# A change to a kernel

A Trainium2 kernel in raw Bass. Each change is traced through the code before it is run; then its result is given, and at the end why.

## The inputs

The reference program's inputs, by name, type and shape:

~~~text
L0_attn_a_x: float32 [2, 1024, 128]
L0_attn_a_Wq: float32 [128, 128]
L0_attn_a_bq: float32 [128]
L0_attn_a_Wk: float32 [128, 128]
L0_attn_a_bk: float32 [128]
L0_attn_a_Wv: float32 [128, 128]
L0_attn_a_bv: float32 [128]
L0_attn_a_Wo: float32 [128, 128]
L0_attn_a_bo: float32 [128]
L0_attn_b_Wq: float32 [128, 128]
L0_attn_b_bq: float32 [128]
L0_attn_b_Wk: float32 [128, 128]
L0_attn_b_bk: float32 [128]
L0_attn_b_Wv: float32 [128, 128]
L0_attn_b_bv: float32 [128]
L0_attn_b_Wo: float32 [128, 128]
L0_attn_b_bo: float32 [128]
L0_ffn_gate_w: float32 [64, 128]
L0_ffn_gate_bias: float32 [64]
L0_ffn_eg_w: float32 [64, 64, 128]
L0_ffn_eu_w: float32 [64, 64, 128]
L0_ffn_ed_w: float32 [64, 128, 64]
L0_ffn_sg_w: float32 [128, 128]
L0_ffn_su_w: float32 [128, 128]
L0_ffn_sd_w: float32 [128, 128]
~~~

## The kernel

This version passes the check below. Parts that the changes do not touch are left out, as marked.

~~~python
from contextlib import ExitStack
import concourse.bass as bass
from concourse import mybir
F32 = mybir.dt.float32
BF16 = mybir.dt.bfloat16
F16 = mybir.dt.float16
I32 = mybir.dt.int32
U32 = mybir.dt.uint32
ACT = mybir.ActivationFunctionType
ALU = mybir.AluOpType
AX = mybir.AxisListType
P = 128
B, S, C = 2, 1024, 128
NT = B * S // P
TB = S // P
H, HD = 16, 8
HG = 4
G = H // HG
NG = B * G
CH = 512
NC = B * S // CH
SLOTS = 6
# ... lines 23 to 32 left out
WIN = 32
# ... lines 34 to 39 left out
def semaphore(nc, env, name):
    env.semaphores.append(nc.alloc_semaphore(name))
    return env.semaphores[-1]
def end_of_layer(nc, env, keep=0):
    nc.clear_and_free_semaphores(env.semaphores[keep:])
    nc.all_engine_barrier()
    env.semaphores = env.semaphores[:keep]
# ... lines 47 to 54 left out
def attend_full(nc, env, tag):
# ... lines 56 to 61 left out
    with ExitStack() as ctx:
        sb = lambda n, s, d: ctx.enter_context(nc.sbuf_tensor(f"{tag}_{n}", s, d))
        ps = lambda n, s, d: ctx.enter_context(nc.psum_tensor(f"{tag}_{n}", s, d))
        sem = lambda n: semaphore(nc, env, f"{tag}_{n}")
        qs, ks, vg, loaded = env.qs, env.ks, env.vg, env.loaded
# ... lines 67 to 81 left out
        weights = env.weights
        bank = sc
# ... lines 84 to 87 left out
        n1 = norm_buffers(nc, ctx, env, tag + "ln", (tiles(raw[0]), raw[1]))
        q1 = route_buffers(nc, ctx, env, tag + "rt", (
            tiles(raw[4][:, 0:CH]), tiles(raw[4][:, CH:2 * CH]),
            *(tiles(raw[3][:, i * CH // 2:(i + 1) * CH // 2].bitcast(BF16)) for i in range(4))))
        send = env.sends[0]
        dispatch_semaphores(nc, env, tag + "ds", send)
        n2 = env.second
# ... lines 95 to 175 left out
            def cut_max(n):
                pool.wait_ge(m_step, 5 * n + 1)
                if n:
                    pool.wait_ge(turned, n)
                pool.tensor_copy(mparts[:, 0, :], m1[:, :]).then_inc(m_step, 1)
                pool.wait_ge(m_step, 5 * n + 2)
                pool.tensor_tensor(m2[:, :], m1[:, :], mparts[:, 0, :], ALU.subtract).then_inc(m_step, 1)
                pool.wait_ge(m_step, 5 * n + 3)
                pool.tensor_copy(mparts[:, 1, :], m2[:, :]).then_inc(m_step, 1)
                pool.wait_ge(m_step, 5 * n + 4)
                pool.tensor_tensor(mparts[:, 2, :], m2[:, :], mparts[:, 1, :], ALU.subtract).then_inc(m_step, 1)
# ... lines 187 to 215 left out
        def _(pe):
# ... lines 217 to 263 left out
            beside, before = first_batch(), second_batch()
# ... lines 265 to 280 left out
            def stage(r, k, nxt, nxt2):
                n = r * 3 + k
                pe.wait_ge(v_ready, n + 1)
                for s in range(STEPS):
# ... lines 285 to 304 left out
                    if in_tail(n, s):
                        next(beside, None)
            stages(stage)
            rest_of(beside)
# ... lines 309 to 317 stand in the diff
                    act.wait_ge(max_ready, n * MAX_IN)
                act.copy(mt[:, :], turn_bank(n)).then_inc(m_copied, 1)
# ... lines 320 to 342 left out
            for jp in range(PAIR):
                act.wait_ge(loaded[0], LOADS)
                act.mul(minus[0][jp], ks[0][:, jp, 0:CH], -1.0).then_inc(minus_ready, 1)
            before = qkv_scalar(act, env, v2, bank2, 1)
# ... lines 347 to 355 left out
            def stage(r, k, nxt, nxt2):
                n = r * 3 + k
                for s in range(STEPS):
# ... lines 359 to 364 stand in the diff
                        if s < STEPS - 1:
                            exponential(n, s + 1, pr)
                        elif nxt:
# ... lines 368 to 377 left out
        def _(dve):
# ... lines 379 to 402 left out
            before = qkv_vector(dve, env, v2, bank2, 1, lows=False)
# ... lines 404 to 429 left out
def attend_banded(nc, env, tag):
# ... lines 431 to 437 left out
    with ExitStack() as ctx:
        sb = lambda n, s, d: ctx.enter_context(nc.sbuf_tensor(f"{tag}_{n}", s, d))
        ps = lambda n, s, d: ctx.enter_context(nc.psum_tensor(f"{tag}_{n}", s, d))
        sem = lambda n: semaphore(nc, env, f"{tag}_{n}")
        qs, ks, vg, loaded = env.qs, env.ks, env.vg, env.loaded
# ... lines 443 to 450 left out
        bank = [ps(f"side{i}", [P, CH], F32) for i in range(2)]
        turn = pv[0][:, :].bitcast(BF16)
        (v_ready, sc_done, red_done, m_step, turned, m_copied, max_ready,
         st_done, exp_done, pv_done, u_out) = map(sem, (
            "v_ready", "sc_done", "red_done", "m_step", "turned", "m_copied",
            "max_ready", "st_done", "exp_done", "pv_done", "u_out"))
        n2, v2 = norm_buffers(nc, ctx, env, tag + "qln"), qkv_buffers(nc, ctx, env, tag + "qkv")
        o, q1 = out_buffers(nc, ctx, env, tag + "o"), route_buffers(nc, ctx, env, tag + "rt")
# ... lines 459 to 464 stand in the diff
        def stages(stage):
            for n in range(NG):
                stage(n // 3, n % 3, n + 1 < NG, n + 2 < NG)
        def score_blocks(s, k, nxt, nxt2):
# ... lines 469 to 493 left out
        def _(pool):
# ... lines 495 to 498 left out
            def cut_max(n, k):
                m = halves(m1[k][:, :, :].rearrange("p j t -> p (j t)"))
                pool.wait_ge(red_done, FREE_SC + (n + 1) * 2 * STEPS)
                if n:
                    pool.wait_ge(turned, n)
                pool.tensor_copy(mparts[:, :, 0, :], m).then_inc(m_step, 1)
                pool.wait_ge(m_step, 4 * n + 1)
                pool.tensor_tensor(halves(m2[:, :]), m, mparts[:, :, 0, :], ALU.subtract).then_inc(m_step, 1)
                pool.wait_ge(m_step, 4 * n + 2)
                pool.tensor_copy(mparts[:, :, 1, :], halves(m2[:, :])).then_inc(m_step, 1)
# ... lines 509 to 515 stand in the diff
                    pool.wait_ge(v2.v_out, 2)
                if nxt:
# ... lines 518 to 527 stand in the diff
            rest_of(route_gpsimd(pool, env, n1, q1, send, 0))
        @block.tensor
        def _(pe):
            def scores(n, k, qt, pr):
                first = 0 if qt else WIN
# ... lines 533 to 551 left out
            def turn_max(n):
                pe.wait_ge(m_step, 4 * n + 4)
                if n:
                    pe.wait_ge(u_out, ONE + 2 * n - 1)
# ... lines 556 to 561 stand in the diff
                pe.wait_ge(v2.v_out, 2)
                yield from out_by_tiles_tensor(pe, env, o, bank, 0)
                yield from norm_of_batch_tensor(pe, env, n1, bank)
                yield from route_tensor(pe, env, n1, q1, bank)
                yield from dispatch_tensor(pe, env, q1, send, bank)
            second, first = second_batch(), first_batch()
            pe.sem_inc(st_done, ONE)
            pe.sem_inc(pv_done, ONE)
            for n in range(2):
                pe.wait_ge(loaded[n], LOADS)
# ... lines 572 to 615 left out
        def _(act):
            act.sem_inc(exp_done, FREE_ST)
            act.sem_inc(u_out, ONE)
            def copy_max(n):
                act.wait_ge(turned, n + 1)
                if n:
# ... lines 622 to 627 stand in the diff
                    act.wait_ge(v2.low_ready, 2 * i + 2)
                    act.wait_ge(v2.mid_ready, 2 * i + 2)
                    for g in range(G):
                        act.dma_start(env.stack[i, G + g].rearrange("s r t -> r s t"),
                                      v2.part[32 * g:32 * g + 32, i, :, :]).then_inc(env.stored[1], 16)
# ... lines 633 to 637 left out
            second, first = second_batch(), first_batch()
# ... lines 639 to 663 left out
            rest_of(first)
        @block.vector
# ... lines 666 to 671 stand in the diff
                yield from out_by_tiles_vector(dve, env, o, bank, 0)
                dve.wait_ge(o.x_ready, TB)
                yield from norm_of_batch_vector(dve, env, n1, 0)
                yield from route_vector(dve, env, n1, q1, send)
                yield from dispatch_vector(dve, env, q1, send, bank)
            second, first = second_batch(), first_batch()
            def reduce_tile(n, k, qt, beside=None):
                first = 0 if qt else WIN
# ... lines 680 to 710 left out
def start(nc, env, d):
    env.loaded = [semaphore(nc, env, f"A_loaded{i}") for i in range(3)]
    env.stored = [semaphore(nc, env, f"A_stored{b}") for b in range(B)]
    with ExitStack() as ctx:
        sem = lambda n: semaphore(nc, env, f"start_{n}")
        x_in, x1_in, projections_in, loaded, made, ones_set, keys_set, biased, first_stored = map(sem, (
            "x_in", "x1_in", "projections_in", "loaded", "made", "ones_set", "keys_set", "biased", "first_stored"))
        bank = side_banks(nc, ctx, "start")
        n, v = norm_buffers(nc, ctx, env, "startln"), qkv_buffers(nc, ctx, env, "startqkv")
        second = env.second = norm_buffers(nc, ctx, env, "startln2", (
# ... lines 721 to 848 left out
def use_projections(env, a):
    env.wqk, env.bqk, env.wv, env.bv = a.wqk, a.bqk, a.wv, a.bv
def use_output(env, a):
    env.wo, env.bo = a.wo, a.bo
def banded_attention(nc, env, tag, held):
    env.stored = [semaphore(nc, env, f"{tag}_stored{b}") for b in range(B)]
    attend_banded(nc, env, tag + "att")
    end_of_layer(nc, env, held)
E, GROUPS, TOPG, TOPK = 64, 8, 4, 6
# ... lines 858 to 864 left out
CUT_RING = 3
# ... lines 866 to 868 left out
def splitter(nc, ctx, env, d):
    sb = lambda n, s, t: ctx.enter_context(nc.sbuf_tensor(f"split_{n}", s, t))
    sem = lambda n: semaphore(nc, env, f"split_{n}")
    w = Env()
    w.raw = [sb(f"raw{q}", [P, PIECE, P], F32) for q in range(len(PIECES))]
    w.cut = [sb(f"cut{i}", [P, PIECE, 2, P], F16) for i in range(CUT_RING)]
    w.top = sb("top", [P, len(PIECES)], F32)
    w.alltop = sb("alltop", [P, len(PIECES)], F32)
    w.pow2 = sb("pow2", [P, 3], F32)
    w.scale = sb("scale", [P, 3], F32)
    w.raw_in = [sem(f"raw_in{q}") for q in range(len(PIECES))]
    w.stored = [sem(f"stored{i}") for i in range(CUT_RING)]
    w.topped, w.reduced, w.step, w.scaled, w.high, w.low = map(sem, ("topped", "reduced", "step", "scaled", "high", "low"))
    w.sources = [d[n].rearrange("p (j c) -> p j c", c=P) for n in ("wg", "wu", "wd")]
    return w
# ... lines 884 to 901 left out
        cut, stored = w.cut[q % CUT_RING], w.stored[q % CUT_RING]
# ... lines 903 to 953 left out
def side_banks(nc, ctx, tag):
    return [ctx.enter_context(nc.psum_tensor(f"{tag}_side{i}", [P, CH], F32)) for i in range(3)]
def rest_of(parts):
    for _ in parts:
        pass
def out_buffers(nc, ctx, env, tag, xb=None):
    sb = lambda n, s: ctx.enter_context(nc.sbuf_tensor(f"{tag}_{n}", s, F32))
# ... lines 961 to 964 left out
    o.ut_done, o.rden_ready, o.att_ready, o.at_done, o.attT_ready, o.out_done, o.xb_ready, o.x_ready = (
        semaphore(nc, env, f"{tag}_{n}") for n in (
            "ut_done", "rden_ready", "att_ready", "at_done", "attT_ready", "out_done", "xb_ready", "x_ready"))
    return o
ROUNDS_OUT = TB // 2
OUT_SLOTS, NORM_SLOTS, ROUTE_SLOTS = 3 * ROUNDS_OUT + 1, 14, 30
SHORT_NORM, SHORT_ROUTE = 7, 20
def out_tensor(pe, env, o, bank, b):
    def turn(i):
        for h in range(2):
            t = 2 * i + h
            if i:
                pe.wait_ge(o.att_ready, t - 1)
            for g in range(G):
                mm = pe.transpose(bank[h][:, g * P:(g + 1) * P], env.u[:, G * b + g, t * P:(t + 1) * P], env.ident[:, :])
            mm.then_inc(o.ut_done, 1)
    def turn_back(i):
        pe.wait_ge(o.att_ready, 2 * i + 2)
        if i:
            pe.wait_ge(o.x_ready, i)
        for h in range(2):
            mm = pe.transpose(bank[2][:, h * P:(h + 1) * P], o.att[:, h, :], env.ident[:, :])
        mm.then_inc(o.at_done, 1)
    def project(i):
        pe.wait_ge(o.attT_ready, i + 1)
        for h in range(2):
            mm = pe.matmul(bank[2][:, (2 + h) * P:(3 + h) * P], o.attT[:, h, :], env.wo[:, :], start=True, stop=True)
        mm.then_inc(o.out_done, 1)
    for i in range(ROUNDS_OUT):
        if i:
            project(i - 1)
        turn(i)
        yield
        yield
        turn_back(i)
        yield
    project(ROUNDS_OUT - 1)
    yield
def out_scalar(act, env, o, bank, b):
    for i in range(ROUNDS_OUT):
        yield
        yield
        act.wait_ge(o.at_done, i + 1)
        if i:
            act.wait_ge(o.out_done, i)
        act.copy(o.attT[:, :, :].rearrange("p a c -> p (a c)"), bank[2][:, 0:2 * P]).then_inc(o.attT_ready, 1)
        yield
    yield
def out_vector(dve, env, o, bank, b, copies=False):
# ... lines 1014 to 1112 left out
def norm_buffers(nc, ctx, env, tag, tiles=None):
    sb = lambda n, s: ctx.enter_context(nc.sbuf_tensor(f"{tag}_{n}", s, F32))
# ... lines 1115 to 1118 left out
    n.step, n.var_ready, n.root_ready, n.xn_ready, n.turned, n.copied = (semaphore(nc, env, f"{tag}_{x}") for x in (
        "step", "var_ready", "root_ready", "xn_ready", "turned", "copied"))
    return n
def norm_of_batch_vector(dve, env, n, b, bank=None):
# ... lines 1123 to 1156 left out
    for _ in range(6):
# ... lines 1158 to 1161 left out
    for _ in range(NORM_SLOTS - 6):
        yield
def norm_of_batch_scalar(act, env, n, bank, slots=NORM_SLOTS):
    for _ in range(slots - 2):
        yield
    for c in range(2):
        act.wait_ge(n.turned, c + 1)
        act.copy(n.xnT[:, c * CH:(c + 1) * CH], bank[c][:, :]).then_inc(n.copied, 1)
        yield
def norm_of_batch_tensor(pe, env, n, bank, slots=NORM_SLOTS):
    for _ in range(slots - 2):
        yield
    for c in range(2):
        for t in range(4 * c, 4 * c + 4):
            pe.wait_ge(n.xn_ready, t + 1)
            mm = pe.transpose(bank[c][:, (t % 4) * P:(t % 4 + 1) * P], n.xn[:, t, :], env.ident[:, :])
        mm.then_inc(n.turned, 1)
        yield
def route_buffers(nc, ctx, env, tag, tiles=None):
    sb = lambda n, s, t=F32: ctx.enter_context(nc.sbuf_tensor(f"{tag}_{n}", s, t))
# ... lines 1182 to 1185 left out
    q.lg_done, q.sig_ready, q.step, q.masked_ready, q.inv_ready, q.weighted_ready, q.kept = (
        semaphore(nc, env, f"{tag}_{n}") for n in (
            "lg_done", "sig_ready", "step", "masked_ready", "inv_ready", "weighted_ready", "kept"))
# ... lines 1189 to 1197 left out
def route_tensor(pe, env, n, q, bank, slots=ROUTE_SLOTS):
    for c in range(2):
        yield
        pe.wait_ge(n.copied, c + 1 if len(bank) == 3 else 2)
        for t in range(4 * c, 4 * c + 4):
            mm = pe.matmul(bank[-1][:, t * E:(t + 1) * E], n.xnT[:, t * P:(t + 1) * P], env.gate[:, :], start=True, stop=True)
        mm.then_inc(q.lg_done, 1)
    for _ in range(slots - 2):
        yield
def route_scalar(act, env, n, q, bank, b, copies=True, slots=ROUTE_SLOTS):
    for c in range(2):
        cs = slice(b * S + c * CH, b * S + (c + 1) * CH)
        if copies:
            if c == 0:
                act.wait_ge(n.copied, 2)
            act.copy(env.xh[:, cs], n.xnT[:, c * CH:(c + 1) * CH]).then_inc(env.xh_ready[b], 1)
        yield
    act.wait_ge(q.lg_done, 2)
    act.activation(q.sc[:, :, :], bank[-1][:, :].rearrange("p (t e) -> p t e", t=TB), ACT.Tanh,
                   scale=0.5).then_inc(q.sig_ready, 1)
    for _ in range(slots - 2):
        yield
# ... lines 1220 to 1231 left out
    for _ in range(14):
# ... lines 1233 to 1310 left out
def send_buffers(nc, ctx, tag, row=None):
    sb = lambda n, s, t=F32: ctx.enter_context(nc.sbuf_tensor(f"{tag}_{n}", s, t))
    send = Env()
    send.row = sb("row", [P, TB, 2 * C], F16) if row is None else row
    send.place, send.weighted = sb("place", [P, TB, E]), sb("weighted", [P, TB, E])
    send.top, send.index, send.weight = sb("top", [P, TB, 8]), sb("index", [P, TB, 8], I32), sb("weight", [P, TB, 8])
    send.count, send.blocks, send.ends = sb("count", [P, E], I32), sb("blocks", [P, E]), sb("ends", [P, E])
    send.base, send.below, send.under = sb("base", [P, E], BF16), sb("below", [P, 1]), sb("under", [P, E])
    send.row_f, send.expert = sb("row_f", [1, P]), sb("expert", [1, P], I32)
    return send
def dispatch_semaphores(nc, env, tag, send):
    (send.high_ready, send.low_ready, send.counted, send.step, send.base_ready, send.ranked, send.below_ready,
     send.turned, send.place_ready, send.index_ready, send.expert_ready) = (semaphore(nc, env, f"{tag}_{n}") for n in (
        "high_ready", "low_ready", "counted", "step", "base_ready", "ranked", "below_ready", "turned", "place_ready",
        "index_ready", "expert_ready"))
def dispatch_tensor(pe, env, q, send, bank):
    keep = q.of_experts.keep
    places = bank[0][:, :].rearrange("p (t e) -> p t e", t=TB)
    pe.wait_ge(q.kept, 1)
    for t in range(TB):
        mm = pe.matmul(bank[1][:, 0:E], env.ones[:, :], keep[:, t, :], start=t == 0, stop=t == TB - 1)
    mm.then_inc(send.counted, 1)
    pe.matmul(places, env.before[:, :], keep[:, :, :], start=True, stop=False, skip_group_check=True)
    for t in range(TB - 1):
        pe.matmul(places[:, t + 1:TB, :], env.ones[:, :], keep[:, t:t + 1, :].to_broadcast([P, TB - 1 - t, E]),
                  start=False, stop=False, skip_group_check=True)
    yield
    pe.wait_ge(send.base_ready, 1)
    pe.matmul(places, env.ones[:, :], send.base[:, :].rearrange("p (o e) -> p o e", o=1).to_broadcast([P, TB, E]),
              start=False, stop=True, skip_group_check=True).then_inc(send.ranked, 1)
    yield
    pe.wait_ge(send.below_ready, 1)
    pe.matmul(bank[1][0:1, E:E + P], send.below[:, :], env.ident[:, :], start=True, stop=True).then_inc(send.turned, 1)
    yield
def dispatch_vector(dve, env, q, send, bank):
    steps = [0]
    def done(ins):
# ... lines 1348 to 1358 left out
    dve.tensor_reduce(send.below[:, :], send.under[:, :], AX.X, ALU.add).then_inc(send.below_ready, 1)
    yield
    dve.wait_ge(send.ranked, 1)
    dve.scalar_tensor_tensor(send.place[:, :, :], bank[0][:, :].rearrange("p (t e) -> p t e", t=TB), 1.0,
                             q.of_experts.keep[:, :, :], ALU.add, ALU.mult).then_inc(send.place_ready, 1)
# ... lines 1364 to 1368 left out
    dve.tensor_scalar(send.index[:, :, :], send.top[:, :, :], 1.0, None, ALU.subtract).then_inc(send.index_ready, 1)
    yield
    dve.wait_ge(send.turned, 1)
    done(dve.tensor_scalar(send.row_f[:, :], bank[1][0:1, E:E + P], float(E - 1), 256.0, ALU.min, ALU.mult))
    dve.tensor_copy(send.expert[:, :], send.row_f[:, :]).then_inc(send.expert_ready, 1)
# ... lines 1374 to 1381 stand in the diff
    for t in range(TB):
        for k in range(SLOTS):
            pool.indirect_dma_start(env.slots_in[b], bass.IndirectOffsetOnAxis(
                ap=send.index[:, t, k:k + 1].bitcast(U32), axis=0), send.row[:, t, :], None).then_inc(env.scattered[b], 16)
            yield
def qkv_buffers(nc, ctx, env, tag, tiles=None):
    sb = lambda n, s, t: ctx.enter_context(nc.sbuf_tensor(f"{tag}_{n}", s, t))
    v = Env()
    v.rest, v.part = tiles or (sb("rest", [P, 3, CH], F32), sb("part", [P, 2, 3, S], BF16))
    v.mm_done, v.high_ready, v.rest_ready, v.mid_ready, v.low_ready, v.v_done, v.v_out = (
        semaphore(nc, env, f"{tag}_{x}") for x in (
# ... lines 1393 to 1433 left out
def store_stacks(sp, env, v, b, which=(0, 1), first_stored=None):
# ... lines 1435 to 1441 left out
def qkv_vector(dve, env, v, bank, b, lows=True):
# ... lines 1443 to 1479 left out
def qkv_gpsimd(pool, env, v, b):
    for k, (i, c) in enumerate(QK):
        pool.wait_ge(v.rest_ready, k + 1)
        pool.wait_ge(v.mid_ready, k + 1)
# ... lines 1484 to 1492 stand in the diff
        sb = lambda n, s, t: ctx.enter_context(nc.sbuf_tensor(f"{tag}_{n}", s, t))
        ps = lambda n, s, t: ctx.enter_context(nc.psum_tensor(f"{tag}_{n}", s, t))
        sem = lambda n: semaphore(nc, env, f"{tag}_{n}")
        spare = [env.queries[:, i, :, :].rearrange("p j t -> p (j t)") for i in range(3)]
        first, shared_w = sb("first", [P, E * 2 * P], F16), sb("shared", [P, 6, P], F16)
        second = env.u[:, :, :].rearrange("p n t -> p (n t)").bitcast(F16)
# ... lines 1499 to 1503 left out
        rows_out = [env.vn[:, 2 * i:2 * i + 2, :, :].rearrange("p n t c -> p (n t c)") for i in range(OUT_RING)]
        rows_back = [sb(f"rows_back{i}", [P, SLOTS, C], F32) for i in range(BACK_RING)]
# ... lines 1506 to 1511 left out
        bank = side_banks(nc, ctx, tag)
        flip = [bank[i][:, :].bitcast(F16)[:, 0:CH] for i in range(2)]
        (first_in, second_in, shared_in, gu_done, sil_ready, hid_ready, high_ready, low_ready, flipped, turned_ready,
         y_done, y_out) = map(sem, ("first_in", "second_in", "shared_in", "gu_done", "sil_ready", "hid_ready", "high_ready",
                                    "low_ready", "flipped", "turned_ready", "y_done", "y_out"))
        (s_gate, s_up, s_sil, s_hid, s_high, s_low, s_down, s_added, ident_ready, extracted, combine_step, combined,
         out_done) = map(sem, ("s_gate", "s_up", "s_sil", "s_hid", "s_high", "s_low", "s_down", "s_added", "ident_ready",
                               "extracted", "combine_step", "combined", "out_done"))
        rows_loaded = [sem(f"rows_loaded{i}") for i in range(X_RING)]
        stored = [sem(f"rows_stored{i}") for i in range(OUT_RING)]
        gathered = [sem(f"gathered{i}") for i in range(BACK_RING)]
# ... lines 1523 to 1529 stand in the diff
                env.xhl[:, :, :].rearrange("p a t -> p (a t)")[:, 0:6 * CH].bitcast(F32).rearrange("p (i c) -> p i c", i=3),
                env.queries[:, :, :, :].rearrange("p i j t -> p (i j t)").rearrange("p (w s t) -> p w s t", w=2, s=3)))
        block = ctx.enter_context(nc.Block())
        stores_before = lambda i, r: len(range(r, i, OUT_RING))
        @block.sync
        def _(sp):
            def load_quad(i):
                b, g = i // QUADS, i % QUADS
                if g == 0:
                    sp.wait_ge(env.scattered[b], ALL_SENT)
                if i >= X_RING:
# ... lines 1541 to 1551 stand in the diff
                                 env.first_d[:, 0:SHARED, i, HALF * h:HALF * h + HALF]).then_inc(shared_in, 16)
            sp.dma_start(shared_w[:, 4:6, :].rearrange("p a c -> p (a c)"), env.shared_d).then_inc(shared_in, 16)
            sp.dma_start(first[:, :], env.first_d[:, SHARED:ROWS, :, :].rearrange("p e i c -> p (e i c)")).then_inc(first_in, 16)
            pairs = env.second_d.rearrange("p j e c -> p (j e c)")
# ... lines 1556 to 1566 stand in the diff
                    sp.wait_ge(combined, 4 * c + 4)
                    sp.dma_start(rows[:, 4 * c:4 * c + 4, :], env.x[:, 4 * c:4 * c + 4, :]).then_inc(out_done, 16)
                sp.wait_ge(out_done, 16 * NC)
            else:
                store_stacks(sp, env, v2, 0)
                sp.wait_ge(env.stored[0], STORES)
# ... lines 1573 to 1575 left out
        def _(pe):
# ... lines 1577 to 1611 left out
            def down(i):
# ... lines 1613 to 1615 left out
                if i >= 2:
                    pe.wait_ge(y_out, i - 1)
# ... lines 1618 to 1622 left out
                mm.then_inc(y_done, 1)
            def shared(c):
                b, cs = c // 2, slice(c * CH, (c + 1) * CH)
                if c == 0:
                    pe.wait_ge(shared_in, 16 * 5)
                if c % 2 == 0:
                    pe.wait_ge(env.xh_ready[b], 2)
                    pe.wait_ge(env.xl_ready[b], 2)
                if c:
                    pe.wait_ge(s_hid, c)
                for i, done in enumerate((s_gate, s_up)):
                    high, low = shared_w[:, 2 * i, :], shared_w[:, 2 * i + 1, :]
# ... lines 1635 to 1641 stand in the diff
                    pe.wait_ge(s_added, c - 1)
                for t in range(4):
                    to, rows = y[c % 2][:, t * P:(t + 1) * P], slice(t * P, (t + 1) * P)
                    pe.matmul(to, shared_high[c % 2][:, rows], shared_w[:, 4, :], start=True, stop=False)
# ... lines 1646 to 1660 stand in the diff
            pe.wait_ge(s_added, NC)
            for i in range(N + 3):
                if i < N:
# ... lines 1664 to 1672 left out
        def _(act):
# ... lines 1674 to 1679 left out
            def high_part(i):
# ... lines 1681 to 1683 left out
                act.copy(parts[i % 2][:, :, 0, :], hid[i % 2][:, :, :]).then_inc(high_ready, 1)
            def copy_turned(i):
                act.wait_ge(flipped, i + 1)
# ... lines 1687 to 1713 stand in the diff
        @block.vector
        def _(dve):
            steps = [0]
            def gate_times_up(i):
# ... lines 1718 to 1721 left out
                dve.scalar_tensor_tensor(hid[i % 2][:, :, :], gu[i % 2][:, :].rearrange("p (j g c) -> p j g c", j=4, g=2)[:, :, 1, :],
                                         env.unscale[:, 5:6], sil[i % 2][:, :, :], ALU.mult, ALU.mult).then_inc(hid_ready, 1)
            def low_part(i):
                dve.wait_ge(high_ready, i + 1)
# ... lines 1726 to 1736 stand in the diff
                    dve.wait_ge(extracted, TB * SLOTS * b + i)
# ... lines 1738 to 1753 stand in the diff
                if c:
                    dve.wait_ge(s_high, c)
# ... lines 1756 to 1821 stand in the diff
            rest_of(norm_of_batch_gpsimd(pool, env, n1))
            for _ in range(12):
                next(rows)
# ... lines 1825 to 1839 stand in the diff
        sb = lambda n, s, t: ctx.enter_context(nc.sbuf_tensor(n, s, t))
        env.semaphores = []
        env.x = sb("x_res", [P, NT, C], F32)
        env.ident = sb("ident", [P, P], F32)
        env.ident16 = sb("ident16", [P, P], BF16)
        env.masks = [sb(f"mask{i}", [P, 2 * BAND], BF16) for i in range(2)]
        env.gate = sb("gate_w", [P, E], F32)
        env.gate_bias = sb("gate_b", [P, E], F32)
        env.fresh = sb("fresh", [P, TB, E], BF16)
        env.fresh_groups = sb("fresh_g", [P, TB, GROUPS], BF16)
        env.minus_half = sb("minus_half", [P, TB], F32)
# ... lines 1851 to 1864 left out
        b_loaded = [ctx.enter_context(nc.semaphore(f"B_loaded{i}")) for i in range(3)]
        env.sp_passed, env.pool_passed = (ctx.enter_context(nc.semaphore(n)) for n in ("sp_passed", "pool_passed"))
        env.zeroed = ctx.enter_context(nc.semaphore("zeroed"))
# ... lines 1868 to 1876 left out
        env.first_d = nc.dram_tensor("first", [P, ROWS, 2, P], F16).ap()
        env.second_d = nc.dram_tensor("second", [P, E // 2, 2, 2 * P], F16).ap()
# ... lines 1879 to 1905 stand in the diff
    d = {"x": get("attn_a_x")}
# ... lines 1907 to 1935 left out
~~~

## The check

Each version is built for the chip and then run in the instruction-level simulator with its race detector on. The run must end, and the outputs must be finite and agree with the reference within bounds. A version can fail by a data race, a semaphore race, a deadlock, NaN or inf, wrong values, a read of memory that it has not written, or a refusal by the build. The simulator fills memory that was never written with NaN and refuses most reads of bytes that still belong to an earlier tile.

## Change 1, to the kernel above

~~~diff
--- before.py
+++ after.py
@@ -309,9 +309,12 @@
         @block.scalar
         def _(act):
             act.sem_inc(exp_done, FREE)
-            for rows in env.slots_in:
-                act.dma_start(rows.rearrange("(p a) c -> p a c", p=P),
-                              env.zero[:, :].rearrange("p (a c) -> p a c", a=1).to_broadcast([P, BLOCKS, 2 * C])).then_inc(env.zeroed, 16)
+            def zero_rows(part):
+                b, i = part // (ZERO_PARTS // B), part % (ZERO_PARTS // B)
+                many = B * BLOCKS // ZERO_PARTS
+                act.dma_start(env.slots_in[b][i * many * P:(i + 1) * many * P, :].rearrange("(p a) c -> p a c", p=P),
+                              env.zero[:, :].rearrange("p (a c) -> p a c", a=1).to_broadcast([P, many, 2 * C])
+                              ).then_inc(env.zeroed, 16)
             def copy_max(n, k):
                 act.wait_ge(turned, n + 1)
                 if n:
@@ -359,6 +362,8 @@
                     act.wait_ge(pv_done, ONE + n * STEPS + s)
                     if s == TB:
                         sums_out(n, 0)
+                    if n and s in (3, 11):
+                        zero_rows(2 * (n - 1) + (s > TB))
                     for off, kk, blk in score_blocks(s, k, nxt, nxt2):
                         above(n + off, blk)
                     for pr in range(2):
@@ -459,6 +464,10 @@
         n1 = norm_buffers(nc, ctx, env, tag + "ln", (n2.xn, n2.xnT))
         send = env.sends[0]
         dispatch_semaphores(nc, env, tag + "ds", send)
+        late = range(TB + EARLY, 2 * TB)
+        rows_back = {j: sb(f"rows_back{j}", [P, SLOTS, C], F32) for j in late}
+        gathered = {j: sem(f"gathered{j}") for j in late}
+        combine_step, combined = sem("combine_step"), sem("combined")
         block = ctx.enter_context(nc.Block())
         mask_q, mask_k = env.masks
         halves = lambda m: m.rearrange("p (a m) -> p a m", a=2)
@@ -509,7 +518,11 @@
                 pool.wait_ge(m_step, 4 * n + 3)
                 pool.tensor_tensor(mparts[:, :, 2, :], halves(m2[:, :]), mparts[:, :, 1, :], ALU.subtract).then_inc(m_step, 1)
             copy_v(0, 0)
+            for j in late[:3]:
+                gather_tile(pool, env, j, rows_back[j], gathered[j])
             cut_max(0, 0)
+            for j in late[3:]:
+                gather_tile(pool, env, j, rows_back[j], gathered[j])
             def stage(r, k, nxt, nxt2):
                 n = r * 3 + k
                 if n + 1 == G:
@@ -518,10 +531,10 @@
                     pool.wait_ge(pv_done, ONE + n * STEPS)
                     pool.sem_inc(env.pool_passed, 1)
                     copy_v(n + 1, (k + 1) % 3)
+                if nxt:
+                    cut_max(n + 1, (k + 1) % 3)
                 if n == 0:
                     rest_of(norm_of_batch_gpsimd(pool, env, n2))
-                if nxt:
-                    cut_max(n + 1, (k + 1) % 3)
                 if n == G + 1:
                     rest_of(norm_of_batch_gpsimd(pool, env, n1))
             stages(stage)
@@ -556,6 +569,9 @@
                 pe.transpose(turn[0:3 * HG * TB, 0:P], mparts[:, :, :, :].rearrange("p h a m -> p (h a m)"),
                              env.ident16[:, :]).then_inc(turned, 1)
             def second_batch():
+                for _ in late:
+                    yield
+                    yield
                 yield from norm_of_batch_tensor(pe, env, n2, bank)
                 yield from qkv_tensor(pe, env, n2, v2, bank)
             def first_batch():
@@ -622,6 +638,9 @@
                     act.wait_ge(max_ready, n * ROWS_IN)
                 act.copy(mt[:, :], turn[0:3 * HG * TB, 0:P]).then_inc(m_copied, 1)
             def second_batch():
+                for _ in late:
+                    yield
+                    yield
                 yield from norm_of_batch_scalar(act, env, n2, bank)
                 yield from qkv_scalar(act, env, v2, bank, 1)
                 for i in range(2):
@@ -666,6 +685,12 @@
         def _(dve):
             dve.sem_inc(red_done, FREE_SC)
             def second_batch():
+                for i, j in enumerate(late):
+                    dve.wait_ge(gathered[j], 16 * SLOTS)
+                    combine_tile(dve, env, j, rows_back[j], combine_step, (SLOTS - 1) * i, combined)
+                    yield
+                    yield
+                dve.wait_ge(combined, len(late))
                 yield from norm_of_batch_vector(dve, env, n2, 1)
                 yield from qkv_vector(dve, env, v2, bank, 1)
             def first_batch():
@@ -1374,8 +1399,9 @@
     yield
 BLOCKS = 112
 QUADS = BLOCKS // 4
+ZERO_PARTS = 2 * (NG - 1)
 def scatter_rows(pool, env, send, b):
-    pool.wait_ge(env.zeroed, 16 * B)
+    pool.wait_ge(env.zeroed, 16 * ZERO_PARTS)
     if b:
         pool.wait_ge(send.index_ready, 1)
         pool.wait_ge(send.low_ready, 2)
@@ -1484,9 +1510,33 @@
         pool.tensor_tensor(v.part[:, i, LOW[i], c * CH:(c + 1) * CH], v.rest[:, k % 3, :],
                            v.part[:, i, MID[i], c * CH:(c + 1) * CH], ALU.subtract).then_inc(v.low_ready, 1)
         yield
-X_RING, OUT_RING, BACK_RING = 3, 3, 3
+X_RING, OUT_RING, BACK_RING = 5, 4, 3
+EARLY = 4
 GROUP = 4
 ALL_SENT = 16 * TB * SLOTS
+SHARED_FROM = OUT_SLOTS + NORM_SLOTS + 6
+def beside_shared(before, shared):
+    def chunks(b):
+        for c in range(2 * b, 2 * b + 2):
+            yield from shared(c)
+    first, second = chunks(0), chunks(1)
+    for slot in range(OUT_SLOTS + NORM_SLOTS + ROUTE_SLOTS + 4):
+        next(before, None)
+        next(first, None)
+        if slot >= SHARED_FROM:
+            next(second, None)
+    for part in (before, first, second):
+        rest_of(part)
+def gather_tile(pool, env, j, rows, done):
+    for k in range(SLOTS):
+        pool.indirect_dma_start(rows[:, k, :], None, env.slots_out[j // TB], bass.IndirectOffsetOnAxis(
+            ap=env.sends[j // TB].index[:, j % TB, k:k + 1].bitcast(U32), axis=0)).then_inc(done, 16)
+def combine_tile(dve, env, j, rows, step, before, done):
+    for k in range(SLOTS):
+        if k:
+            dve.wait_ge(step, before + k)
+        dve.scalar_tensor_tensor(env.x[:, j, :], rows[:, k, :], env.sends[j // TB].weight[:, j % TB, k:k + 1],
+                                 env.x[:, j, :], ALU.mult, ALU.add).then_inc(done if k == SLOTS - 1 else step, 1)
 def experts(nc, env, tag, last):
     N = B * QUADS
     with ExitStack() as ctx:
@@ -1523,7 +1573,7 @@
         env.scattered = [sem(f"scattered{b}") for b in range(B)]
         o, n1, q1 = (out_buffers(nc, ctx, env, tag + "o"), norm_buffers(nc, ctx, env, tag + "ln"),
                      route_buffers(nc, ctx, env, tag + "rt"))
-        sends = [env.sends[0], send_buffers(nc, ctx, tag + "sd", spare[0].bitcast(F16).rearrange("p (t c) -> p t c", t=TB))]
+        sends = env.sends
         dispatch_semaphores(nc, env, tag + "ds", sends[1])
         if not last:
             n2, v2 = norm_buffers(nc, ctx, env, tag + "qln", (n1.xn, n1.xnT)), qkv_buffers(nc, ctx, env, tag + "qkv", (
@@ -1541,11 +1591,6 @@
                     sp.wait_ge(gu_done, i - X_RING + 1)
                 sp.dma_start_transpose(rows_in[i % X_RING][:, :, :],
                                        env.slots_in[b][g * CH:(g + 1) * CH, :]).then_inc(rows_loaded[i % X_RING], 16)
-            def store_quad(i):
-                b, g = i // QUADS, i % QUADS
-                sp.wait_ge(y_out, i + 1)
-                sp.dma_start(env.slots_out[b][g * CH:(g + 1) * CH, :].rearrange("(a p) c -> p a c", p=P),
-                             rows_out[i % OUT_RING].rearrange("p (a c) -> p a c", a=4)).then_inc(stored[i % OUT_RING], 16)
             for i in range(2):
                 for h in range(2):
                     sp.dma_start(shared_w[:, 2 * i + h, :].rearrange("p (e c) -> p e c", e=SHARED),
@@ -1556,11 +1601,8 @@
             sp.dma_start(second[:, 0:E * P], pairs[:, 0:E * P]).then_inc(second_in, 16)
             sp.wait_ge(o.ut_done, TB)
             sp.dma_start(second[:, E * P:2 * E * P], pairs[:, E * P:2 * E * P]).then_inc(second_in, 16)
-            for i in range(N + 5):
-                if i < N:
-                    load_quad(i)
-                if i >= 5:
-                    store_quad(i - 5)
+            for i in range(N):
+                load_quad(i)
             if last:
                 rows = env.out.rearrange("b s c -> (b s) c").rearrange("(t p) c -> p t c", p=P)
                 for c in range(NC):
@@ -1635,7 +1677,8 @@
                     pe.matmul(gu[i][:, :], high, env.xh[:, cs], start=True, stop=False)
                     pe.matmul(gu[i][:, :], high, env.xl[:, cs], start=False, stop=False)
                     pe.matmul(gu[i][:, :], low, env.xh[:, cs], start=False, stop=True).then_inc(done, 1)
-            def shared_back(c):
+                yield
+                yield
                 pe.wait_ge(s_high, c + 1)
                 pe.wait_ge(s_low, c + 1)
                 if c >= 2:
@@ -1646,15 +1689,14 @@
                     pe.matmul(to, shared_high[c % 2][:, rows], shared_w[:, 5, :], start=False, stop=False)
                     mm = pe.matmul(to, shared_low[c % 2][:, rows], shared_w[:, 4, :], start=False, stop=True)
                 mm.then_inc(s_down, 1)
-            rest_of(out_tensor(pe, env, o, bank, 1))
-            rest_of(norm_of_batch_tensor(pe, env, n1, bank))
-            rest_of(route_tensor(pe, env, n1, q1, bank))
-            rest_of(dispatch_tensor(pe, env, q1, sends[1], bank))
-            for c in range(NC + 1):
-                if c < NC:
-                    shared(c)
-                if c:
-                    shared_back(c - 1)
+                yield
+                yield
+            def before():
+                yield from out_tensor(pe, env, o, bank, 1)
+                yield from norm_of_batch_tensor(pe, env, n1, bank)
+                yield from route_tensor(pe, env, n1, q1, bank)
+                yield from dispatch_tensor(pe, env, q1, sends[1], bank)
+            beside_shared(before(), shared)
             pe.wait_ge(ident_ready, 1)
             pe.wait_ge(first_in, 16)
             pe.wait_ge(s_hid, NC)
@@ -1687,27 +1729,45 @@
                 if i >= 2:
                     act.wait_ge(y_done, i - 1)
                 act.copy(turned[i % 2][:, :], flip[i % 2]).then_inc(turned_ready, 1)
+            def evict(i):
+                act.wait_ge(y_done, i + 1)
+                if i >= OUT_RING:
+                    act.wait_ge(stored[i % OUT_RING], 16 * (i // OUT_RING))
+                act.copy(rows_out[i % OUT_RING], y[i % 2][:, :]).then_inc(y_out, 1)
+            def store(i):
+                b, g = i // QUADS, i % QUADS
+                act.wait_ge(y_out, i + 1)
+                act.dma_start(env.slots_out[b][g * CH:(g + 1) * CH, :].rearrange("(a p) c -> p a c", p=P),
+                              rows_out[i % OUT_RING].rearrange("p (a c) -> p a c", a=4)).then_inc(stored[i % OUT_RING], 16)
             def shared(c):
                 act.wait_ge(s_gate, c + 1)
                 if c:
                     act.wait_ge(s_hid, c)
                 act.activation(shared_sil, gu[0][:, :], ACT.Silu, scale=env.unscale[:, 0:1]).then_inc(s_sil, 1)
+                yield
                 act.wait_ge(s_hid, c + 1)
                 if c >= 2:
                     act.wait_ge(s_down, c - 1)
                 act.copy(shared_high[c % 2], shared_hid).then_inc(s_high, 1)
-            rest_of(out_scalar(act, env, o, bank, 1))
-            rest_of(norm_of_batch_scalar(act, env, n1, bank))
-            rest_of(route_scalar(act, env, n1, q1, bank, 1))
-            for c in range(NC):
-                shared(c)
-            for i in range(N + 2):
+                yield
+                yield
+                yield
+            def before():
+                yield from out_scalar(act, env, o, bank, 1)
+                yield from norm_of_batch_scalar(act, env, n1, bank)
+                yield from route_scalar(act, env, n1, q1, bank, 1)
+            beside_shared(before(), shared)
+            for i in range(N + 5):
                 if i < N:
                     silu(i)
                 if 1 <= i < N + 1:
                     high_part(i - 1)
-                if i >= 2:
+                if i >= 5:
+                    store(i - 5)
+                if 2 <= i < N + 2:
                     copy_turned(i - 2)
+                if 4 <= i < N + 4:
+                    evict(i - 4)
             if not last:
                 rest_of(norm_of_batch_scalar(act, env, n2, bank))
                 rest_of(qkv_scalar(act, env, v2, bank, 0))
@@ -1726,11 +1786,6 @@
                 dve.wait_ge(hid_ready, i + 1)
                 dve.tensor_tensor(parts[i % 2][:, :, 1, :], hid[i % 2][:, :, :], parts[i % 2][:, :, 0, :],
                                   ALU.subtract).then_inc(low_ready, 1)
-            def evict(i):
-                dve.wait_ge(y_done, i + 1)
-                if i >= OUT_RING:
-                    dve.wait_ge(stored[i % OUT_RING], 16 * (i // OUT_RING))
-                dve.tensor_copy(rows_out[i % OUT_RING], y[i % 2][:, :]).then_inc(y_out, 1)
             def extract(b, i):
                 send, t, k = sends[b], i // SLOTS, i % SLOTS
                 if i or b:
@@ -1738,16 +1793,10 @@
                 dve.scalar_tensor_tensor(under[:, :], send.place[:, t, :], send.top[:, t, k:k + 1], send.weighted[:, t, :],
                                          ALU.is_equal, ALU.mult, accum_out=send.weight[:, t, k:k + 1]).then_inc(extracted, 1)
             def combine(j):
-                b, t = j // TB, j % TB
                 dve.wait_ge(gathered[j % BACK_RING], 16 * SLOTS * (j // BACK_RING + 1))
-                if t == 0:
-                    dve.wait_ge(extracted, TB * SLOTS * (b + 1))
-                for k in range(SLOTS):
-                    if k:
-                        dve.wait_ge(combine_step, (SLOTS - 1) * j + k)
-                    dve.scalar_tensor_tensor(env.x[:, j, :], rows_back[j % BACK_RING][:, k, :], sends[b].weight[:, t, k:k + 1],
-                                             env.x[:, j, :], ALU.mult, ALU.add).then_inc(
-                                                 combined if k == SLOTS - 1 else combine_step, 1)
+                if j % TB == 0:
+                    dve.wait_ge(extracted, TB * SLOTS * (j // TB + 1))
+                combine_tile(dve, env, j, rows_back[j % BACK_RING], combine_step, (SLOTS - 1) * j, combined)
             def shared(c):
                 dve.wait_ge(s_sil, c + 1)
                 dve.wait_ge(s_up, c + 1)
@@ -1756,66 +1805,55 @@
                     dve.wait_ge(s_low, c)
                 dve.scalar_tensor_tensor(shared_hid, gu[1][:, :], env.unscale[:, 5:6], shared_sil,
                                          ALU.mult, ALU.mult).then_inc(s_hid, 1)
+                yield
                 dve.wait_ge(s_high, c + 1)
                 dve.wait_ge(s_hid, c + 1)
                 if c >= 2:
                     dve.wait_ge(s_down, c - 1)
                 dve.tensor_tensor(shared_low[c % 2], shared_hid, shared_high[c % 2], ALU.subtract).then_inc(s_low, 1)
-            def add_shared(c):
+                yield
                 dve.wait_ge(s_down, c + 1)
                 xs = env.x[:, 4 * c:4 * c + 4, :].rearrange("p t c -> p (t c)")
                 dve.scalar_tensor_tensor(xs, y[c % 2][:, :], env.unscale[:, 4:5], xs, ALU.mult, ALU.add).then_inc(s_added, 1)
+                yield
+                yield
             dve.tensor_copy(ident_h[:, :], env.ident[:, :]).then_inc(ident_ready, 1)
-            rest_of(out_vector(dve, env, o, bank, 1))
-            dve.wait_ge(o.x_ready, ROUNDS_OUT)
-            rest_of(norm_of_batch_vector(dve, env, n1, 1))
-            rest_of(route_vector(dve, env, n1, q1, sends[1]))
-            rest_of(dispatch_vector(dve, env, q1, sends[1], bank))
-            for c in range(NC + 1):
-                if c < NC:
-                    shared(c)
-                if c:
-                    add_shared(c - 1)
+            def before():
+                yield from out_vector(dve, env, o, bank, 1)
+                dve.wait_ge(o.x_ready, ROUNDS_OUT)
+                yield from norm_of_batch_vector(dve, env, n1, 1)
+                yield from route_vector(dve, env, n1, q1, sends[1])
+                yield from dispatch_vector(dve, env, q1, sends[1], bank)
+            beside_shared(before(), shared)
             dve.wait_ge(q1.weighted_ready, 1)
-            dve.wait_ge(s_added, NC)
-            for i in range(N + 4):
+            for i in range(N + 1):
                 if i < N:
                     gate_times_up(i)
                 if 1 <= i < N + 1:
                     low_part(i - 1)
-                if i >= 4:
-                    evict(i - 4)
                 if i < N:
                     for j in range(2 * (i % QUADS), 2 * (i % QUADS) + 2):
                         if j < TB * SLOTS:
                             extract(i // QUADS, j)
                 if i >= QUADS + 9 and (i - QUADS) % 3 == 0 and (i - QUADS - 9) // 3 < TB:
                     combine((i - QUADS - 9) // 3)
-            after = iter(())
             if not last:
                 dve.wait_ge(combined, TB)
-                after = norm_of_batch_vector(dve, env, n2, 0)
-                for _ in range(6):
-                    next(after)
-                combine(TB)
-                rest_of(after)
+                rest_of(norm_of_batch_vector(dve, env, n2, 0))
                 for r in range(OUT_RING):
                     dve.wait_ge(stored[r], 16 * stores_before(N, r))
                 rest_of(qkv_vector(dve, env, v2, bank, 0))
-            for j in range(TB + (not last), 2 * TB):
+            for j in range(TB, 2 * TB if last else TB + EARLY):
                 combine(j)
         @block.gpsimd
         def _(pool):
             def gather(j):
-                b, t = j // TB, j % TB
-                if t == 0:
+                if j % TB == 0:
                     for r in range(OUT_RING):
-                        pool.wait_ge(stored[r], 16 * stores_before(QUADS * (b + 1), r))
+                        pool.wait_ge(stored[r], 16 * stores_before(QUADS * (j // TB + 1), r))
                 if j >= BACK_RING:
                     pool.wait_ge(combined, j - BACK_RING + 1)
-                for k in range(SLOTS):
-                    pool.indirect_dma_start(rows_back[j % BACK_RING][:, k, :], None, env.slots_out[b], bass.IndirectOffsetOnAxis(
-                        ap=sends[b].index[:, t, k:k + 1].bitcast(U32), axis=0)).then_inc(gathered[j % BACK_RING], 16)
+                gather_tile(pool, env, j, rows_back[j % BACK_RING], gathered[j % BACK_RING])
             rows = scatter_rows(pool, env, sends[0], 0)
             for _ in range(16):
                 next(rows)
@@ -1825,15 +1863,12 @@
             rest_of(route_gpsimd(pool, env, n1, q1, sends[1], 1))
             rest_of(rows)
             rest_of(scatter_rows(pool, env, sends[1], 1))
-            for j in range(2 * TB):
+            for j in range(2 * TB if last else TB + EARLY):
                 gather(j)
-                if j == TB + 1 and not last:
+                if j == TB and not last:
                     rest_of(norm_of_batch_gpsimd(pool, env, n2))
-def moe_buffers(nc, ctx, env, tag, last=False):
-    env.xhl = ctx.enter_context(nc.sbuf_tensor(f"{tag}_xhl", [P, 2, B * S], F16))
-    env.xh, env.xl = env.xhl[:, 0, :], env.xhl[:, 1, :]
+def moe_semaphores(nc, env, tag):
     env.xh_ready, env.xl_ready = ([semaphore(nc, env, f"{tag}_{n}{b}") for b in range(B)] for n in ("xh_ready", "xl_ready"))
-    env.sends = [send_buffers(nc, ctx, tag + "send")]
 def transformer(nc, d, out):
     env = Env()
     with ExitStack() as ctx:
@@ -1879,27 +1914,30 @@
         env.shared_d = nc.dram_tensor("shared", [P, 2 * P], F16).ap()
         env.slots_in = [nc.dram_tensor(f"slots_in{b}", [BLOCKS * P, 2 * C], F16).ap() for b in range(B)]
         env.slots_out = [nc.dram_tensor(f"slots_out{b}", [BLOCKS * P, C], F32).ap() for b in range(B)]
-        with ExitStack() as layer:
-            moe_buffers(nc, layer, env, "M1")
-            held = len(env.semaphores)
-            with ExitStack() as attention:
-                env.weights = splitter(nc, attention, env, d)
-                use_projections(env, env.a)
-                use_output(env, env.a)
-                start(nc, env, d)
-                attend_full(nc, env, "Aatt")
-            end_of_layer(nc, env, held)
-            env.stored = [semaphore(nc, env, f"M1_stored{b}") for b in range(B)]
-            env.loaded = b_loaded
-            use_projections(env, env.b)
-            experts(nc, env, "M1ex", False)
-            end_of_layer(nc, env)
-        with ExitStack() as layer:
-            moe_buffers(nc, layer, env, "M2")
-            use_output(env, env.b)
-            banded_attention(nc, env, "B", len(env.semaphores))
-            experts(nc, env, "M2ex", True)
-            end_of_layer(nc, env)
+        env.xhl = sb("xhl", [P, 2, B * S], F16)
+        env.xh, env.xl = env.xhl[:, 0, :], env.xhl[:, 1, :]
+        env.sends = [send_buffers(nc, ctx, "send0")]
+        moe_semaphores(nc, env, "M1")
+        held = len(env.semaphores)
+        with ExitStack() as attention:
+            env.weights = splitter(nc, attention, env, d)
+            use_projections(env, env.a)
+            use_output(env, env.a)
+            start(nc, env, d)
+            attend_full(nc, env, "Aatt")
+        end_of_layer(nc, env, held)
+        env.sends.append(send_buffers(nc, ctx, "send1", env.qs[0].rearrange("p j t -> p (j t)").bitcast(F16).rearrange(
+            "p (t c) -> p t c", t=TB)))
+        env.stored = [semaphore(nc, env, f"M1_stored{b}") for b in range(B)]
+        env.loaded = b_loaded
+        use_projections(env, env.b)
+        experts(nc, env, "M1ex", False)
+        end_of_layer(nc, env)
+        moe_semaphores(nc, env, "M2")
+        use_output(env, env.b)
+        banded_attention(nc, env, "B", len(env.semaphores))
+        experts(nc, env, "M2ex", True)
+        end_of_layer(nc, env)
 def lay_out(np, inputs):
     get = lambda n: np.asarray(inputs["L0_" + n])
     by_width = lambda a: a.reshape(-1, G, HG, HD).transpose(0, 1, 3, 2).reshape(-1, C)
~~~

### Trace

1. The hunks, in order.
 - attend_full scalar: two whole zeroing DMAs become `zero_rows(part)` over `env.slots_in`, semaphore `env.zeroed`.
 - attend_full stage: `zero_rows` is issued at steps 3 and 11 of trips n ≥ 1.
 - attend_banded set-up: `late`, four `rows_back`, four `gathered`, `combine_step`, `combined`.
 - attend_banded gpsimd: gathers around `cut_max(0, 0)`; `cut_max(n + 1)` now precedes the norm.
 - attend_banded tensor, scalar and vector: eight extra slots in `second_batch`, with `combine_tile` on vector.
 - `scatter_rows`: waits for 16 * ZERO_PARTS.
 - Constants: X_RING 5, OUT_RING 4, EARLY; helpers `beside_shared`, `gather_tile`, `combine_tile`.
 - experts: `sends = env.sends`; stores leave the sync queue.
 - experts tensor, scalar, vector: `shared` becomes a generator; `evict` moves from vector to scalar, and scalar gains `store`; the vector loop becomes `range(N + 1)`; combining stops at TB + EARLY when not last.
 - experts gpsimd: gathers bounded the same way.
 - transformer: `xhl` and `sends` live for the whole kernel; `moe_semaphores` per layer.

2. Zeroing counts. NG = 2 * 4 = 8, so ZERO_PARTS = 14 and `many` = 2 * 112 / 14 = 16. At n = 1, s = 3 the part is 0; at n = 1, s = 11 it is 1; at n = 7, s = 11 it is 13. Part 6 gives b = 0, i = 6, rows 12288 to 14336, the end of 112 * 128 = 14336. Part 7 starts b = 1. All rows are covered once, and `pool.wait_ge(env.zeroed, 16 * ZERO_PARTS)` asks for 224, exactly the total of fourteen DMAs. Since it asks for the whole sum, partial DMA increments, which the Trainium skill's DMA page warns of, cannot satisfy it early. Who fills `env.zero`, and whether it stays intact that late, is in lines left out.

3. `beside_shared`. Does each engine advance one chunk by equal slots? Tensor yields 2 + 2, scalar 1 + 3, vector 1 + 1 + 2: four each. Chunk 0 takes slots 0 to 3 and chunk 1 slots 4 to 7. The second pair starts at SHARED_FROM = 25 // 2 + ..., which needs correcting: ROUNDS_OUT = 4, so OUT_SLOTS = 13 and SHARED_FROM = 13 + 14 + 6 = 33.

4. With 33, chunk 2 starts after `route_scalar` has passed its `env.xh` copies at slots 27 and 28. Tensor's `pe.wait_ge(env.xh_ready[b], 2)` then waits on scalar instructions already issued. Chunk 0 waits for `shared_in` 80, and the sync queue issues all five of those loads before its wait on `o.ut_done`. Within a chunk, tensor's gate matmul, scalar's Silu, vector's multiply, scalar's copy, vector's subtract and tensor's down matmul follow in slot order. No cycle shows here. Where `shared_sil` and its companions live is left out.

5. Eviction on scalar. Iteration i runs silu(i), high_part(i-1), store(i-5), copy_turned(i-2), evict(i-4). The store waits `y_out` ≥ i - 4, which evict(i-5) gave one iteration earlier; this wait also covers the copy landing before the DMA reads `rows_out`. evict(4) at i = 8 waits `stored[0]` ≥ 16, issued by store(0) at i = 5. Tensor's `pe.wait_ge(y_out, i - 1)` for down(i-4) needs evict(i-6), done at scalar iteration i - 2. The last trip, i = N + 4, does only store(N-1). Closed.

6. Removed `dve.wait_ge(s_added, NC)`. Is combine's read of `env.x` still ordered after the shared add? combine waits `gathered`, the gather waits `stored`, the stored rows come from `y_done`, and tensor keeps `pe.wait_ge(s_added, NC)` before its expert loop. The chain holds.

7. The vector expert loop. BLOCKS = 112, so QUADS = 28, and `N = B * QUADS` = 56. The loop is now `for i in range(N + 1)`, so i runs 0 to 56. gate_times_up covers 0 to 55, and low_part(i-1) covers 0 to 55, ending at i = 56. The old trips 57 to 59 served evict, but did they serve anything else?

8. The combine test in the same loop is `if i >= QUADS + 9 and (i - QUADS) % 3 == 0 and (i - QUADS - 9) // 3 < TB`. It holds at i = 37, 40, 43, 46, 49, 52, 55, giving combine(0) to combine(6). combine(7) belongs to i = 28 + 9 + 21 = 58. The old `range(N + 4)` reached 59 and so included 58; the new one stops at 56. Tile 7 is never combined.

9. What follows in the first experts call (`last` False): `dve.wait_ge(combined, TB)` asks for 8. `combined` is incremented only by the last of the six operations of each `combine_tile`. Seven calls precede the wait, so it stands at 7. The remaining calls, `for j in range(TB, 2 * TB if last else TB + EARLY): combine(j)`, come after the wait on the same queue. No other engine increments `combined`. Vector stops for ever, on every schedule.

10. Others follow it. gpsimd's gather(8) waits for 6 and passes; the norm work at `j == TB` then needs vector's norm, which never starts. The block cannot end, so the banded layer and its `late` gathers are never reached. In the last layer the same loop would also skip tile 7, leaving `combined` at 15 against the output's need for 16 when c = 3.

11. Remaining places. `late` = 12 to 15 uses `sends[1]`, whose index and weight are separate buffers from the overlaid `row`. combine_tile's `before` = 5 * i matches five step increments per tile. The four new `rows_back` add 12 KiB per partition in attend_banded; the total there cannot be formed. The added gathers are indirect DMAs from gpsimd, the engine that the Trainium skill's DMA page gives for indirect transfers.

12. Weighing. The certain fault is the shortened vector loop: seven increments against a wait for eight in the first expert layer. Unseen allocation of `rows_in`, `shared_sil` or SBUF space could bring something else first, but no printed line shows that. The forecast is a hang at `dve.wait_ge(combined, TB)`.

Verdict before the run: it deadlocks (chance of passing: 3 in 100).

### Result

The version deadlocked.

~~~text
DeadlockException: Deadlock detected!
simulate(): machine quiescent with 52 timeline(s) still parked — deadlock:
  core 0 I-12346: parked on SemWait { wait: SyncWait { sync_type: semaphore, id: 186, ant_name: Some("M1exqln_xn_ready"), wait_mode: sem_ge_imm, wait_value: Some(1), wait_reg: None }, receive_overhead_ns: 29 }
  core 0 I-13199: parked on SemWait { wait: SyncWait { sync_type: semaphore, id: 187, ant_name: Some("M1exqln_turned"), wait_mode: sem_ge_imm, wait_value: Some(1), wait_reg: None }, receive_overhead_ns: 8 }
[cut]
~~~

## Trying a fix

Steps 8 and 9 found this fault. The parked waits for M1exqln_xn_ready at 1 and M1exqln_turned at 1 belong to the n2 norm, which vector starts only after `combined` reaches 8. Restoring trip 58 supplies tile 7 in both expert layers; the message is cut, so vector's wait is unseen.

~~~diff
--- before.py
+++ after.py
@@ -1827,5 +1827,5 @@
             beside_shared(before(), shared)
             dve.wait_ge(q1.weighted_ready, 1)
-            for i in range(N + 1):
+            for i in range(N + 3):
                 if i < N:
                     gate_times_up(i)
~~~

With N = 56 the last trip is 58, so combine(7) runs and `combined` reaches 8 before the norm; in the last layer it can reach 16. Trips 57 and 58 add nothing else, since the other calls are bounded by N. gather(7) needs only five combined tiles. The risk is a second fault hidden so far: the late gathers, the overlaid buffers, or a race around the stores moved to scalar. Chance of passing: 82 in 100.

The patched version passed the check.

The run confirms that the longer loop ends the deadlock in the simulator; the patched version was not run on a chip. The patch cures the fault, adds no waits but those that belong to combine(7) and gives up no part of the change: `evict` stays on scalar. The last layer uses the same loop, so no other printed place needs mending. The hidden second fault that the forecast feared did not appear in the check.

## Why change 1 failed

The rule is the code's arithmetic: a wait must not ask for more than the increments that can come before it. The passing kernel was protected by `range(N + 4)`, whose last trip, 59, lay beyond the trip of combine(7). That bound served `evict`, and the combine test depended on it as well. A chip would hang too (not run); the Trainium skill's page on hangs names unsatisfiable semaphore waits as a cause.

The trace in hindsight. The forecast was right, by the right cause: step 8 counted the missing trip and step 9 the wait for 8.

Step 10 is false where it says of the last layer "leaving `combined` at 15". Without tile 7, `combine_step` stands at 7 × 5 = 35. combine(8) adds one, making 36, then waits for 5 × 8 + 1 = 41. Vector stops there and `combined` stays at 7.

Step 2 left `env.zero`, and step 4 `shared_sil`, to lines left out. The patched version settles those doubts for the simulator, along with the space doubt of step 11.

To carry over. When work is moved out of a software-pipelined loop and its bound is cut, list every other body in the loop with its last trip, and compare the increments left with every wait that counts them, in the loop, after it and on the other engines.
